# A change to a kernel

A Trainium2 kernel in raw Bass. Each change is traced through the code before it is run; then its result is given, and at the end why.

## The kernel

This version passes the check below. Parts that the changes do not touch are left out, as marked.

~~~python
from contextlib import ExitStack
import concourse.bass as bass
from concourse import mybir
F32 = mybir.dt.float32
F32R = mybir.dt.float32r
BF16 = mybir.dt.bfloat16
I32 = mybir.dt.int32
U32 = mybir.dt.uint32
ALU = mybir.AluOpType
ACT = mybir.ActivationFunctionType
AX_X = mybir.AxisListType.X
AX_XY = mybir.AxisListType.XY
# ... lines 13 to 36 left out
NE, EI, SI = 8, 176, 352
EW = 2 * KC * EI + 2 * E
# ... lines 39 to 41 left out
WN = NE * EW + SW
# ... lines 43 to 55 left out
        def sem(name):
            return ctx.enter_context(nc.semaphore(name))
# ... lines 58 to 62 left out
        m.at, m.sem = at, sem
# ... lines 64 to 93 left out
def qkv_stage(nc, m, a):
    at, sem, bank = m.at, m.sem, m.bank
# ... lines 96 to 99 left out
    NQ = E + 2 * P + P
    wraw = at("wqkv_raw", [P, KC, NQ], F32, b); b += KC * NQ * 4
    wh = at("wqkv_h", [P, KC, NQ], F32R, b); b += KC * NQ * 4
    wl = at("wqkv_l", [P, KC, NQ], F32R, b); b += KC * NQ * 4
# ... lines 104 to 171 left out
    def cut(act, tb):
        for u in range(3):
# ... lines 174 to 176 left out
            nc.scalar.activation(part[:, tb % 2, u, 0, :], rot[:, u, :], ACT.Copy).then_inc(part_hi, 1)
    def take_v(act, tb):
        act.wait_ge(v_ps, tb + 1)
        act.wait_ge(const_ready, 2)
        for i in range(TPB):
            nc.scalar.activation(m.VS[:, tb * TPB + i, :, 0:HD],
                                 bank[V_BANK[tb]][:, i * P:(i + 1) * P].rearrange("p (k d) -> p k d", k=KV),
                                 ACT.Copy).then_inc(v_out, 1)
    def low_parts(pool, tb):
        for u in range(3):
            pool.wait_ge(part_hi, 3 * tb + u + 1)
            nc.gpsimd.tensor_tensor(part[:, tb % 2, u, 1, :], rot[:, u, :], part[:, tb % 2, u, 0, :],
                                    ALU.subtract).then_inc(part_lo, 1)
    def rope(dve, tb):
# ... lines 191 to 206 left out
        nc.vector.tensor_tensor(rot[:, 0, :], prod[:, 0, :], prod[:, 1, :], ALU.subtract).then_inc(rot_ready, 1)
# ... lines 208 to 222 left out
    def project_scalar(act):
# ... lines 224 to 226 left out
        nc.scalar.activation(wh[:], wraw[:], ACT.Copy).then_inc(wh_ready, 1)
        def take_xt(g):
            for kc in range(KC):
                act.wait_ge(xt_ps, g * KC + kc + 1)
                nc.scalar.activation(m.xTh[:, kc, g * BLK:(g + 1) * BLK], bank[kc][:], ACT.Copy).then_inc(xt_hi, 1)
# ... lines 232 to 255 left out
    def project_gpsimd(pool):
# ... lines 257 to 270 left out
        nc.gpsimd.tensor_tensor(wl[:], wraw[:], wh[:], ALU.subtract).then_inc(w_ready, 1)
# ... lines 272 to 277 left out
    def project_vector(dve):
# ... lines 279 to 290 left out
        def low(g):
            for kc in range(KC):
                dve.wait_ge(xt_hi, g * KC + kc + 1)
                cols = slice(g * BLK, (g + 1) * BLK)
                nc.vector.tensor_tensor(m.xTl[:, kc, cols], bank[kc][:], m.xTh[:, kc, cols],
                                        ALU.subtract).then_inc(xt_lo, 1)
# ... lines 297 to 308 left out
    def project_tensor(pe):
# ... lines 310 to 319 left out
        def project_qk(tb):
# ... lines 321 to 324 left out
            for j in range(4):
# ... lines 326 to 329 left out
                mm = three(nc, bank[4 + j][:], [(wh[:, kc, j * P:(j + 1) * P], wl[:, kc, j * P:(j + 1) * P],
# ... lines 331 to 345 left out
    def project_v(pe, tb):
# ... lines 347 to 349 left out
        for i in range(TPB):
            tok = slice(tb * BLK + i * P, tb * BLK + (i + 1) * P)
            mm = three(nc, bank[V_BANK[tb]][:, i * P:(i + 1) * P],
                       [(m.xTh[:, kc, tok], m.xTl[:, kc, tok], wh[:, kc, 4 * P:], wl[:, kc, 4 * P:])
# ... lines 354 to 365 left out
def attention_stage(nc, m, a):
    at, sem, bank = m.at, m.sem, m.bank
# ... lines 368 to 399 left out
        sem(n) for n in ("lut_in", "idx_in", "lut_prod", "lut_add", "f_hi", "f_lo"))
# ... lines 401 to 406 left out
        sem(n) for n in ("o_out", "den_out", "den_in", "rden_ready", "rden_out", "rec_in", "norm_done"))
# ... lines 408 to 411 left out
    SP = bank[4:7]
# ... lines 413 to 450 left out
    def take_o(act, n):
# ... lines 452 to 455 left out
        nc.scalar.activation(osb[:, n % 2, :], OB[:], ACT.Copy).then_inc(o_done, 1)
# ... lines 457 to 464 left out
    with nc.Block() as block:
# ... lines 466 to 513 left out
        def low_part(pool, c):
            cols = slice(c * PIECE, (c + 1) * PIECE)
            if c == 0:
                pool.wait_ge(f_hi, 1)
                nc.gpsimd.tensor_tensor(m.wol[:], m.wo[:], m.woh[:], ALU.subtract).then_inc(f_lo, 1)
            pool.wait_ge(f_hi, c + 2)
            nc.gpsimd.tensor_tensor(m.fl[:, cols], wsum[:, c % 2, :], m.fh[:, cols], ALU.subtract).then_inc(f_lo, 1)
        def max_parts(pool, n):
# ... lines 522 to 528 left out
            nc.gpsimd.tensor_tensor(mpt[:, 1, :], mres[:, 0, :], mpt[:, 0, :], ALU.subtract).then_inc(mp_done, 1)
# ... lines 530 to 541 left out
        def take_high(act, c):
            cols = slice(c * PIECE, (c + 1) * PIECE)
            act.wait_ge(lut_add, (c + 1) * (LUT - 1))
            nc.scalar.activation(m.fh[:, cols], wsum[:, c % 2, :], ACT.Copy).then_inc(f_hi, 1)
        @block.scalar
        def _(act):
            m.project_scalar(act)
            for n in range(NG):
                if n == 2 or n >= 5 and n % 4 == 1:
                    if n == 2:
                        act.wait_ge(m.wo_in, 16)
                        nc.scalar.activation(m.woh[:], m.wo[:], ACT.Copy).then_inc(f_hi, 1)
# ... lines 554 to 683 left out
def ffn_stage(nc, m, a):
    at, sem, bank = m.at, m.sem, m.bank
# ... lines 686 to 709 left out
    m.raw1 = raw = at("w1_raw", [P, 6, KC, E], F32, b); b += 6 * KC * E * 4
    m.wh1 = wh = at("w1_h", [P, 4, KC, E], F32R, b); b += 4 * KC * E * 4
    m.wl1 = wl = at("w1_l", [P, 4, KC, E], F32R, b); b += 4 * KC * E * 4
# ... lines 713 to 724 left out
        sem(n) for n in ("t_w_in", "t_c_in", "t_const", "wc_ps", "t_wh", "t_wl"))
    m.stats, m.var, m.rstd, m.xa_ready, m.xb_ready = (sem(n) for n in ("t_stats", "t_var", "t_rstd", "t_xa", "t_xb"))
    ctx_hi, ctx_lo, gu_ps, silu_done, h_done, hi_done, lo_done, down_done, s_done = (
        sem(n) for n in ("ctx_hi", "ctx_lo", "gu_ps", "f_silu_done", "h_done", "hi_done", "lo_done", "down_done", "s_done"))
    gate_done, gs_done, x_done = sem("gate_done"), sem("gs_done"), sem("x_done")
    NQ = NI + 1
# ... lines 731 to 755 left out
    with nc.Block() as block:
        @block.sync
        def _(sp):
# ... lines 759 to 761 left out
            for j, n in enumerate(("wx_t", "ww", "wk", "wr", "wv", "wout")):
                sp.dma_start(raw[:, j, :, :], a[n].rearrange("(c p) n -> p c n", p=P)).then_inc(w_in, 16)
# ... lines 764 to 776 left out
        def _(pool):
# ... lines 778 to 781 left out
            for g in range(NB - 1):
                for i in range(2):
                    inverse_deviation(pool, m, g, i)
                if g == 0:
                    pool.wait_ge(wh_ready, 4)
                    nc.gpsimd.tensor_tensor(wl[:, 1:4, :, :], raw[:, 2:5, :, :], wh[:, 1:4, :, :], ALU.subtract).then_inc(wl_ready, 1)
                    nc.gpsimd.tensor_tensor(m.wol1[:], raw[:, 5, :, :], m.woh1[:], ALU.subtract).then_inc(wl_ready, 1)
        @block.scalar
        def _(act):
            last = slice((m.NPIECE - 1) * m.PIECE, m.NLUT)
            nc.scalar.activation(m.fh[:, last], m.wsum[:, (m.NPIECE - 1) % 2, :], ACT.Copy).then_inc(m.f_hi, 1)
            def cut_ctx(tb):
                act.wait_ge(m.norm_done, KC * (tb * BLK // S + 1))
                cols = slice(tb * BLK, (tb + 1) * BLK)
                nc.scalar.activation(ch[:, :, cols], m.ctxT[:, :, cols], ACT.Copy).then_inc(ctx_hi, 1)
            for tb in range(NB):
                for c, (i0, n) in enumerate(pieces):
# ... lines 799 to 807 left out
                    nc.scalar.activation(hh[0:n, k % 3, :], hf[0:n, k % 2, :], ACT.Copy).then_inc(hi_done, 1)
                    if tb == 0 and c >= NI - NB:
                        cut_ctx(c - NI + NB)
                    if tb == 1 and c < 4:
# ... lines 812 to 814 left out
                        nc.scalar.activation(wh[:, 1 + c, :, :] if c < 3 else m.woh1[:], raw[:, 2 + c, :, :],
                                             ACT.Copy).then_inc(wh_ready, 1)
                if tb == NB - 1:
                    act.wait_ge(wc_ps, 1)
                    nc.scalar.activation(wh[:, 0, :, :], wc_banks()[:, :, 0:E], ACT.Copy).then_inc(wh_ready, 1)
# ... lines 820 to 822 left out
        def _(dve):
            last = slice((m.NPIECE - 1) * m.PIECE, m.NLUT)
            dve.wait_ge(m.f_hi, m.NPIECE + 1)
            nc.vector.tensor_tensor(m.fl[:, last], m.wsum[:, (m.NPIECE - 1) % 2, :], m.fh[:, last], ALU.subtract).then_inc(m.f_lo, 1)
            def low_ctx(tb):
                cols = slice(tb * BLK, (tb + 1) * BLK)
                dve.wait_ge(ctx_hi, tb + 1)
                nc.vector.tensor_tensor(cl[:, :, cols], m.ctxT[:, :, cols], ch[:, :, cols],
                                        ALU.subtract).then_inc(ctx_lo, 1)
            for tb in range(NB):
                for c, (i0, n) in enumerate(pieces):
# ... lines 834 to 845 left out
                    nc.vector.tensor_tensor(hl[0:n, k % 3, :], hf[0:n, k % 2, :], hh[0:n, k % 3, :],
                                            ALU.subtract).then_inc(lo_done, 1)
# ... lines 848 to 855 left out
                if tb == NB - 1:
                    dve.wait_ge(wh_ready, 5)
                    nc.vector.tensor_tensor(wl[:, 0, :, :], wc_banks()[:, :, 0:E], wh[:, 0, :, :],
                                            ALU.subtract).then_inc(wl_ready, 1)
# ... lines 860 to 862 left out
        def _(pe):
# ... lines 864 to 872 left out
            def join_weights():
                pe.wait_ge(w_in, 16 * 6)
                s = slot_free(NB, 0)
                for i in range(KC):
                    for mc in range(KC):
                        mm = nc.tensor.matmul(bank[s + i][:, 0:E], raw[:, 0, mc, i * P:(i + 1) * P], raw[:, 1, mc, :],
# ... lines 879 to 940 left out
def norm(nc, dve, m, g, i):
    dve.wait_ge(m.rstd, 2 * g + i + 1)
    for j in range(TPB):
        n = g * TPB + j
        if i == 0:
            nc.vector.tensor_scalar(m.xa[:, j, :], m.x[:, n, :], m.mv1[:, n, 0:1], m.rstd1[:, n:n + 1],
                                    ALU.subtract, ALU.mult).then_inc(m.xa_ready, 1)
        else:
            nc.vector.tensor_scalar(m.xb[:, n, :], m.xa[:, j, :], m.mv2[:, j, 0:1], m.rstd2[:, j:j + 1],
                                    ALU.subtract, ALU.mult).then_inc(m.xb_ready, 1)
LH, LD = 4, 64
NCH = 2 * B
# ... lines 953 to 958 left out
HALVES = [1, 2, 4, 8, 16, 32, 64]
NL = 1 + len(HALVES)
# ... lines 961 to 963 left out
def time_mix_scales(nc, m):
    at, sem = m.at, m.sem
# ... lines 966 to 971 left out
    q_done, odd_zero, r_done, k_done, tot_done = (sem(n) for n in ("q_done", "odd_zero", "r_done", "k_done", "tot_done"))
    m.lev_ps, m.r_back = sem("lev_ps"), sem("r_back")
    m.q_done, m.odd_zero, m.r_done, m.k_done, m.tot_done = q_done, odd_zero, r_done, k_done, tot_done
# ... lines 975 to 983 left out
    def scale_k(pool, s, g):
# ... lines 985 to 991 left out
        if l >= 2:
            pool.wait_ge(k_done, (l - 2) * NCH + g + 1)
        nc.gpsimd.tensor_tensor(k[:, :, 0, :], k[:, :, 0, :],
                                t[:, :, 1].unsqueeze(2).broadcast_to([P, S // (2 * s), s]),
                                ALU.mult).then_inc(k_done, 1)
# ... lines 997 to 1037 left out
def time_mix_in_stage(nc, m, a):
    at, sem, bank = m.at, m.sem, m.bank
# ... lines 1040 to 1058 left out
    raw, wh, wl, cols3 = m.raw1, m.wh1, m.wl1, m.cols3
# ... lines 1060 to 1064 left out
    before = at("before", [P, P + NE], F32, b); b += (P + NE) * 4
# ... lines 1066 to 1088 left out
    m.raw = at("m_raw", [P, WN], F32, b); b += WN * 4
    assert b <= nc.sbuf_usable_end, b
    rt_done, exp_done, rk_ps, idx_done, ones_ready, table_in = (
        sem(n) for n in ("e_rt", "e_exp", "e_rk_ps", "e_idx", "e_ones", "e_table"))
    m.xr_ready, m.scat = sem("e_xr"), [sem(f"e_scat{i}") for i in range(NXR)]
    NSTEP, NIDX = 22, 15
    def routed_rows(dve, n):
        if n >= NXR:
            dve.wait_ge(m.scat[n % NXR], 16 * 2 * (n // NXR))
        nc.vector.tensor_scalar(m.xr[:, n % NXR, 0:E], m.x[:, n, :], m.mv1[:, n, 0:1], m.rstd1[:, n:n + 1],
                                ALU.subtract, ALU.mult).then_inc(m.xr_ready, 1)
# ... lines 1100 to 1108 left out
        sem(n) for n in names)
# ... lines 1110 to 1134 left out
    with nc.Block() as block:
# ... lines 1136 to 1158 left out
        def _(act):
            def out_b(g):
# ... lines 1161 to 1167 left out
                nc.scalar.activation(yh[:, :, g * BLK:(g + 1) * BLK], yf[:, g % 2, :, :], ACT.Copy).then_inc(yh_ready, 1)
            def out_a(g):
                for kc in range(KC):
# ... lines 1171 to 1173 left out
                    nc.scalar.activation(xt[:, kc, :], bank[kc], ACT.Copy).then_inc(xt_ready, 1)
# ... lines 1175 to 1199 left out
        def _(dve):
            def once_normed(g):
                if g >= 1:
                    dve.wait_ge(ta_ps, g * KC)
                for j in range(TPB):
                    n = g * TPB + j
                    nc.vector.tensor_scalar(xa[:, j, :], m.x[:, n, :], m.mv1[:, n, 0:1], m.rstd1[:, n:n + 1],
                                            ALU.subtract, ALU.mult).then_inc(xa_ready, 1)
            def low(g):
                dve.wait_ge(yh_ready, g + 1)
                cols = slice(g * BLK, (g + 1) * BLK)
                nc.vector.tensor_tensor(yl[:, :, cols], yf[:, g % 2, :, :], yh[:, :, cols],
                                        ALU.subtract).then_inc(yl_ready, 1)
            def wide(v):
                return v.unsqueeze(2).broadcast_to([P, NT, NE])
            def route(step):
# ... lines 1216 to 1225 left out
                elif step == 1:
                    ins = tt(rt["l"][:], rt["l"][:], wide(r1[:, 0, :]), ALU.subtract)
# ... lines 1228 to 1353 left out
        def _(pe):
# ... lines 1355 to 1381 left out
                        mm = nc.tensor.matmul(bank[7][:, n * NE:(n + 1) * NE], xt[:, kc, j * P:(j + 1) * P],
                                              m.gw[:, kc, :], start=(kc == 0), stop=(kc == KC - 1))
                mm.then_inc(lt_ps, 1)
            def sum_tiles():
                pe.wait_ge(rt_done, 17)
                pe.wait_ge(lt_out, 1)
                pe.wait_ge(table_in, 16 * 6)
                pe.wait_ge(ones_ready, 1)
                nc.tensor.matmul(bank[7][:, 2 * P:3 * P], rt["e"][:].rearrange("p n e -> p (n e)"), ones[:], start=True,
                                 stop=True).then_inc(rk_ps, 1)
            def count_before():
                pe.wait_ge(idx_done, 1)
                nc.tensor.matmul(bank[7][:, 0:NT * NE], tri[:], rt["e"][:].rearrange("p n e -> p (n e)"), start=True,
                                 stop=False)
                nc.tensor.matmul(bank[7][:, 0:NT * NE], sums[:], before[:, 0:P], start=False, stop=True)
                nc.tensor.matmul(bank[7][:, NT * NE:NT * NE + NE], sums[:], before[:, P:], start=True, stop=True
                                 ).then_inc(rk_ps, 1)
            def project(g, first, end):
                cols = slice(g * BLK, (g + 1) * BLK)
                pe.wait_ge(yl_ready, g + 1)
                if g == 0:
                    pe.wait_ge(m.gs_done, NB)
                for i, (kind, c) in enumerate(ITEMS[first:end], first):
                    k = g * NIT + i
                    if k >= RING:
                        pe.wait_ge(act_out if taken_by(ITEMS[(k - RING) % NIT][0]) == "act" else dve_out, order(k - RING))
                    if kind == "v":
                        for j in range(2):
                            tok = slice(g * BLK + (2 * c + j) * P, g * BLK + (2 * c + j + 1) * P)
                            mm = three(nc, rbank(k)[:, j * E:(j + 1) * E],
                                       [(yh[:, kc, tok], yl[:, kc, tok], wh[:, 3, kc, :], wl[:, 3, kc, :])
                                        for kc in range(KC)])
                    else:
                        w = "wkr".index(kind)
                        ch = slice(c * P, (c + 1) * P)
                        mm = three(nc, rbank(k), [(wh[:, w, kc, ch], wl[:, w, kc, ch], yh[:, kc, cols], yl[:, kc, cols])
                                                  for kc in range(KC)])
                    mm.then_inc(pr_ps, 1)
            turn_b(0)
            turn_a(0)
            turn_b(1)
            project(0, 0, 2)
            logits(0)
            turn_a(1)
            project(0, 2, 4)
            logits(1)
            turn_a(2)
            project(0, 4, 6)
            logits(2)
            project(0, 6, NIT)
            turn_b(2)
            project(1, 0, 2)
            turn_a(3)
            project(1, 2, 3)
            logits(3)
            project(1, 3, NIT)
            turn_b(3)
            project(2, 0, 1)
            sum_tiles()
            project(2, 1, 3)
            count_before()
            project(2, 3, NIT)
            project(3, 0, NIT)
def time_mix_stage(nc, m, a):
    at, sem, bank = m.at, m.sem, m.bank
    b = m.p3
    A = [at(f"A{g}", [P, NS, CH], F32, b + g * NS * CH * 4) for g in range(NCH)]; b += NCH * NS * CH * 4
    R2 = [at(f"recept2_{g}", [P, NH, S], F32, m.raw_at + g * NH * S * 4) for g in range(NCH)]
    m.R2 = R2
    AD = [at(f"AD{g}", [P, NS, QB], F32, b + g * NS * QB * 4) for g in range(NCH)]
    Q, TOT, b = m.Q, m.TOT, m.tot_end
    kT = [at(f"kT{i}", [P, NC, P], F32, b + i * NC * P * 4) for i in range(2)]; b += 2 * NC * P * 4
    ST = [at(f"state{i}", [P, NC, LD], F32, b + i * NC * LD * 4) for i in range(2)]; b += 2 * NC * LD * 4
    yl = at("ty_l", [P, KC, T], F32R, m.base + KC * T * 4)
    masks = at("masks", [P, SMALL + 1, QB], I32, b); b += (SMALL + 1) * QB * 4
    diag = at("diag", [P, QB], F32, b); b += QB * 4
# ... lines 1458 to 1464 stand in the diff
    m.s = at("s_tok", [P, NT, E], F32, m.base + 2 * KC * T * 4)
    names = ("mask_in", "a_zero", "lev_take", "ad_put", "kt_ps", "kt_done", "u_ps", "st_done", "ty_ps", "tyh_done", "tyl_done",
             "so_ps", "so_done")
    (mask_in, a_zero, lev_take, ad_put, kt_ps, kt_done, u_ps, st_done, ty_ps, tyh_done, tyl_done, so_ps, so_done) = (
        sem(n) for n in names)
    m.xa1 = at("m_xa", [P, TPB, E], F32, m.base + 3 * KC * T * 4)
    m.wl = at("m_l", [P, WN], F32R, m.raw_at)
    m.wh = at("m_h", [P, WN], F32R, m.p3)
    m.e_xa, m.e_wh, m.e_wl = sem("e_xa"), sem("e_wh"), sem("e_wl")
    def once_normed(dve, g):
        for j in range(TPB):
            n = g * TPB + j
            nc.vector.tensor_scalar(m.xa1[:, j, :], m.x[:, n, :], m.mv1[:, n, 0:1], m.rstd1[:, n:n + 1],
                                    ALU.subtract, ALU.mult).then_inc(m.e_xa, 1)
    SHARED = slice(NE * EW, WN)
# ... lines 1480 to 1489 stand in the diff
    def both_heads(l, g):
        return bank[(l * NCH + g) % 4 * 2].rearrange("p (c h q) -> p c h q", h=NH, q=QB)
    with nc.Block() as block:
        @block.sync
        def _(sp):
            sp.dma_start(masks[:], a["masks"]).then_inc(mask_in, 16)
            sp.dma_start(diag[:], a["diag"]).then_inc(mask_in, 16)
            sp.dma_start(m.raw[:, SHARED], a["experts_w"][:, SHARED]).then_inc(raw_in, 16)
            sp.wait_ge(lev_ps, (SMALL + 1) * NCH)
            sp.wait_ge(r_back, NH * NCH)
            for i in range(2):
                c = slice(i * NE * EW // 2, (i + 1) * NE * EW // 2)
                sp.dma_start(m.raw[:, c], a["experts_w"][:, c]).then_inc(raw_in, 16)
            sp.wait_ge(raw_in, 48)
        @block.gpsimd
        def _(pool):
            nc.gpsimd.memset(heads[:], 0.0).then_inc(heads_ready, 1)
            pool.wait_ge(heads_ready, 1)
            for h in range(NH):
                nc.gpsimd.memset(heads[h * LD:(h + 1) * LD, h:h + 1], 1.0).then_inc(heads_ready, 1)
                pool.wait_ge(heads_ready, 2 + h)
            for g in range(KC, NCH):
                m.zero_odd(pool, g)
            for g in range(KC, NCH):
                m.pair_decays(pool, 1, g)
                m.scale_k(pool, 1, g)
            for s in HALVES[1:]:
                for g in range(NCH):
                    m.pair_decays(pool, s, g)
                for g in range(NCH):
# ... lines 1520 to 1527 stand in the diff
            nc.scalar.activation(yh[:, ct, bb * S:(bb + 1) * S], m.psum[:, 2 * (g % 2):2 * (g % 2) + 2, :]
# ... lines 1529 to 1535 stand in the diff
                    other = slice((1 - h) * LD, (2 - h) * LD)
                    nc.scalar.activation(R2[g][other, h, :], m.ident1[other, 0:1].broadcast_to([LD, S]), ACT.Copy,
                                         scale=0.0).then_inc(r2_zero, 1)
            for g in range(NCH):
                act.wait_ge(r_done, NCH + g + 1)
                for h in range(NH):
                    rows = slice(h * LD, (h + 1) * LD)
                    nc.scalar.activation(R2[g][rows, h, :], group(m.R, g)[rows, :], ACT.Copy).then_inc(r2_in, 1)
            for g in range(NCH):
                act.wait_ge(lev_ps, 2 * ((g + 2) % NCH + 1))
                nc.scalar.activation(A[g][:].rearrange("p n t -> p (n t)"), m.ident1[:, 0:1].broadcast_to([P, NS * CH]),
                                     ACT.Copy, scale=0.0).then_inc(a_zero, 1)
            for g in range(NCH):
                act.wait_ge(r_done, SMALL * NCH + g + 1)
                for h in range(NH):
                    rows = slice(h * LD, (h + 1) * LD)
                    nc.scalar.activation(group(m.R, g)[rows, :], R2[g][rows, h, :], ACT.Copy).then_inc(r_back, 1)
            for g in range(NCH):
                act.wait_ge(a_zero, g + 1)
                act.wait_ge(lev_take, SMALL * NCH + g + 1)
                for q in range(4):
                    r = slice(QB * q, QB * (q + 1))
                    nc.scalar.activation(A[g][r, :, r], AD[g][r, :, :], ACT.Copy).then_inc(ad_put, 1)
            for g in range(NCH):
                act.wait_ge(kt_ps, g + 1)
                if g >= 2:
# ... lines 1562 to 1579 stand in the diff
            bb, ct = divmod(g, KC)
            v = slice(bb * S, (bb + 1) * S)
            nc.vector.tensor_tensor(yl[:, ct, v], m.psum[:, 2 * (g % 2):2 * (g % 2) + 2, :].rearrange("p b c -> p (b c)"),
# ... lines 1583 to 1588 stand in the diff
                    dve.wait_ge(lev_ps, 2 * g + l + 1)
                    w = bank[2 * g + l][:, 0:NS].unsqueeze(2).broadcast_to([P, NS, QB])
                    if l == 0:
                        nc.vector.tensor_tensor(AD[g][:], w, diag[:].unsqueeze(1).broadcast_to([P, NS, QB]),
                                                ALU.mult).then_inc(lev_take, 1)
                    else:
                        dve.wait_ge(lev_take, 2 * g + 1)
                        nc.vector.copy_predicated(AD[g][:], masks[:, 1, :].unsqueeze(1).broadcast_to([P, NS, QB]),
                                                  w).then_inc(lev_take, 1)
                    return
                dve.wait_ge(lev_ps, k + 1)
                ps = lbanks(l, g)
                if l <= SMALL:
                    dve.wait_ge(lev_take, k - NCH + 1)
                    for h in range(NH):
                        mm = nc.vector.copy_predicated(AD[g][:, h * NC:(h + 1) * NC, :],
                                                       masks[:, l, :].unsqueeze(1).broadcast_to([P, NC, QB]),
                                                       both_heads(l, g)[:, :, h, :])
                    mm.then_inc(lev_take, 1)
                elif l == SMALL + 1:
                    dve.wait_ge(a_zero, g + 1)
                    nc.vector.tensor_copy(A[g][0:QB, :, QB:2 * QB], ps[0:QB, :, 0:QB])
                    nc.vector.tensor_copy(A[g][2 * QB:3 * QB, :, 3 * QB:], ps[2 * QB:3 * QB, :, 0:QB]
                                          ).then_inc(lev_take, 1)
                else:
                    nc.vector.tensor_copy(A[g][0:2 * QB, :, 2 * QB:], ps[0:2 * QB]).then_inc(lev_take, 1)
            for g in range(KC, NCH):
                m.multiply(dve, 0, g)
                m.scale_r(dve, 0, g)
                m.multiply(dve, 1, g)
            dve.wait_ge(mask_in, 16 * 2)
            for g in range(NCH):
                m.scale_r(dve, 1, g)
                take_level(0, g)
                take_level(1, g)
            for l in range(2, NL):
                for g in range(NCH):
                    m.scale_r(dve, l, g)
                    take_level(l, g)
            dve.wait_ge(tot_done, 4 * NCH)
            dve.wait_ge(k_done, 4 * NCH)
            for n in range(NXR):
                m.routed_rows(dve, n)
            for g in range(NCH):
                dve.wait_ge(u_ps, g + 1)
                u = bank[6 + g % 2]
                if g >= 2:
                    dve.wait_ge(ty_ps, g - 1)
                if g == 0:
                    dve.wait_ge(tot_done, NCH * len(HALVES))
                nc.vector.tensor_copy(ST[g % 2][:, 1, :], u[:, 0:LD]).then_inc(st_done, 1)
                for c in range(1, NC - 1):
# ... lines 1641 to 1665 stand in the diff
                k = l * NCH + g
                if k >= 4:
                    pe.wait_ge(lev_take, k - 3 if k < NL * NCH - 2 else k - 1)
                if l >= 1:
                    pe.wait_ge(r_done, (l - 1) * NCH + g + 1)
                if l >= 2:
                    pe.wait_ge(k_done, (l - 2) * NCH + g + 1)
                kk, rr, ps = group(m.K, g), group(m.R, g), lbanks(l, g)
                if l == 2:
                    pe.wait_ge(r2_in, NH * (g + 1))
                    pe.wait_ge(r2_zero, NH * (g + 1))
                if l == SMALL + 1:
                    pe.wait_ge(r_back, NH * (g + 1))
                if l <= SMALL:
                    for c in range(NC):
                        for q in range(4):
                            t = c * CH + q * QB
                            mm = nc.tensor.matmul(both_heads(l, g)[QB * q:QB * (q + 1), c, :, :], kk[:, t:t + QB],
                                                  R2[g][:, :, t:t + QB], start=True, stop=True)
                    mm.then_inc(lev_ps, 1)
                    return
                for n in range(NS):
                    h, c = divmod(n, NC)
                    ch = slice(h * LD, (h + 1) * LD)
                    if l == SMALL + 1:
                        for q in (0, 2):
                            t = c * CH + q * QB
                            mm = nc.tensor.matmul(ps[QB * q:QB * (q + 1), n, 0:QB], kk[ch, t:t + QB],
                                                  rr[ch, t + QB:t + 2 * QB], start=True, stop=True)
                    else:
                        t = c * CH
                        mm = nc.tensor.matmul(ps[0:2 * QB, n, :],
                                              kk[ch, t:t + 2 * QB], rr[ch, t + 2 * QB:t + CH], start=True, stop=True)
                mm.then_inc(lev_ps, 1)
            def turn_k(g):
                pe.wait_ge(k_done, (NL - 2) * NCH + g + 1)
                if g >= 1:
                    pe.wait_ge(kt_done, g)
                else:
                    pe.wait_ge(lev_take, (NL - 1) * NCH)
                for c in range(NC):
                    mm = nc.tensor.transpose(bank[4 + c // 4][:, c % 4 * P:(c % 4 + 1) * P],
                                             group(m.K, g)[:, c * CH:(c + 1) * CH], m.ident1[:])
                mm.then_inc(kt_ps, 1)
            def update(g):
                bb, ct = divmod(g, KC)
                pe.wait_ge(kt_done, g + 1)
                if g >= 2:
                    pe.wait_ge(st_done, (g - 1) * (NC - 1))
                for c in range(NC - 1):
                    for h in range(NH):
                        ch = slice(h * LD, (h + 1) * LD)
                        mm = nc.tensor.matmul(bank[6 + g % 2][ch, c * LD:(c + 1) * LD], kT[g % 2][:, c, ch],
                                              m.V[:, bb * NC + c, ct * P + h * LD:ct * P + (h + 1) * LD],
                                              start=True, stop=True)
                mm.then_inc(u_ps, 1)
            def output(g):
                bb, ct = divmod(g, KC)
                pe.wait_ge(st_done, (g + 1) * (NC - 1))
                pe.wait_ge(ad_put, 4 * (g + 1))
                pe.wait_ge(r_done, (NL - 1) * NCH + g + 1)
                if g >= 2:
                    pe.wait_ge(tyl_done, g - 1)
                def out(c, h):
                    return m.psum[h * LD:(h + 1) * LD, 2 * (g % 2) + c // 4, c % 4 * CH:(c % 4 + 1) * CH]
                for c in range(NC):
                    for h in range(NH):
                        mm = nc.tensor.matmul(out(c, h), m.V[:, bb * NC + c, ct * P + h * LD:ct * P + (h + 1) * LD],
                                              A[g][:, h * NC + c, :], start=True, stop=(c == 0))
                    for h in range(NH if c else 0):
                        ch = slice(h * LD, (h + 1) * LD)
                        mm = nc.tensor.matmul(out(c, h), ST[g % 2][ch, c, :], group(m.R, g)[ch, c * CH:(c + 1) * CH],
                                              start=False, stop=True)
                mm.then_inc(ty_ps, 1)
            def out_product(i):
                for n in range(2 * i, 2 * i + 2):
# ... lines 1742 to 1758 left out
            for l in range(2, NL - 1):
                for g in range(NCH):
                    level(l, g)
            level(NL - 1, 0)
            level(NL - 1, 1)
            turn_k(0)
            level(NL - 1, 2)
            turn_k(1)
            level(NL - 1, 3)
# ... lines 1768 to 1770 left out
            pe.wait_ge(lev_take, NL * NCH)
# ... lines 1772 to 1789 left out
def experts_stage(nc, m, a):
    at, sem, bank = m.at, m.sem, m.bank
# ... lines 1792 to 1801 left out
    wh, wl = m.wh, m.wl
# ... lines 1803 to 1829 left out
        sem(n) for n in names)
# ... lines 1831 to 1834 left out
    NQ = NSC + 1
# ... lines 1836 to 1846 left out
    with nc.Block() as block:
# ... lines 1848 to 1879 left out
        def _(act):
            def high_x(g):
                s = slot(g * NQ)
                for kc in range(KC):
# ... lines 1884 to 1886 left out
                    nc.scalar.activation(xh[:, g % 2, kc, :], bank[s + kc], ACT.Copy).then_inc(xh_ready, 1)
# ... lines 1888 to 1894 left out
            def high(tb, c):
# ... lines 1896 to 1903 left out
                nc.scalar.activation(hh[0:n, k % 3, :], hf[0:n, k % 3, :], ACT.Copy).then_inc(hi_done, 1)
            def keep_shared(tb):
                act.wait_ge(down_done, (tb + 1) * NSC)
                nc.scalar.activation(so[:, tb * TPB:(tb + 1) * TPB, :], m.psum[:, 4:8, 0:E], ACT.Copy).then_inc(so_done, 1)
            def routed(i):
# ... lines 1909 to 1913 left out
                if 0 <= i - 1 < NTL:
# ... lines 1915 to 1918 left out
                    nc.scalar.activation(hth[:, j % 2, :, :], bank[4 + j % 2][:, 0:2 * P].rearrange("p (c t) -> p c t", c=2),
                                         ACT.Copy).then_inc(hth_done, 1)
                if 0 <= i - 2 < NTL:
# ... lines 1922 to 1927 left out
                    nc.scalar.activation(yo[:, j % 4, :], bank[6 + j % 2][:, 0:E], ACT.Copy, scale=wt[:, j:j + 1]
                                         ).then_inc(yo_done, 1)
                if 0 <= i + 2 < NTL:
# ... lines 1931 to 1934 left out
                    nc.scalar.activation(xth[:, j % 2, :, :], bank[j % 2][:, 0:E].rearrange("p (c t) -> p c t", c=KC),
                                         ACT.Copy).then_inc(xth_done, 1)
# ... lines 1937 to 1961 left out
        def _(dve):
            def low_x(g):
                s = slot(g * NQ)
                for kc in range(KC):
# ... lines 1966 to 1968 left out
                    nc.vector.tensor_tensor(xl[:, g % 2, kc, :], bank[s + kc], xh[:, g % 2, kc, :],
                                            ALU.subtract).then_inc(xl_ready, 1)
# ... lines 1971 to 1979 left out
            def low_h(tb, c):
# ... lines 1981 to 1985 left out
                nc.vector.tensor_tensor(hl[0:n, k % 3, :], hf[0:n, k % 3, :], hh[0:n, k % 3, :],
                                        ALU.subtract).then_inc(lo_done, 1)
            def routed(i):
# ... lines 1989 to 1996 left out
                if 0 <= i - 1 < NTL:
# ... lines 1998 to 2001 left out
                    nc.vector.tensor_tensor(htl[:, j % 2, :, :], bank[4 + j % 2][:, 0:2 * P].rearrange("p (c t) -> p c t", c=2),
                                            hth[:, j % 2, :, :], ALU.subtract).then_inc(htl_done, 1)
                if 0 <= i + 2 < NTL:
# ... lines 2005 to 2008 left out
                    nc.vector.tensor_tensor(xtl[:, j % 2, :, :], bank[j % 2][:, 0:E].rearrange("p (c t) -> p c t", c=KC),
                                            xth[:, j % 2, :, :], ALU.subtract).then_inc(xtl_done, 1)
# ... lines 2011 to 2079 left out
        def _(pe):
            def slot_free(q):
                if q >= 2:
                    tb, i = divmod(q - 2, NQ)
                    if i == 0:
                        pe.wait_ge(xl_ready, KC * (tb + 1))
                    else:
                        pe.wait_ge(h_done, tb * NSC + i)
                return slot(q)
            def turn(g):
                s = slot_free(g * NQ)
                pe.wait_ge(xa_ready, TPB * (g + 1))
                for kc in range(KC):
                    for i in range(TPB):
                        mm = nc.tensor.transpose(bank[s + kc][:, i * P:(i + 1) * P], xa[:, i, kc * P:(kc + 1) * P],
                                                 m.ident1[:])
                    mm.then_inc(t_ps, 1)
            def up(tb, c):
                s = slot_free(tb * NQ + 1 + c)
                if c == 0:
                    pe.wait_ge(xl_ready, KC * (tb + 1))
                for w in range(2):
                    mm = three(nc, bank[s + w][0:SC[c][1], :],
                               [(wgu(wh, w, kc, c), wgu(wl, w, kc, c), xh[:, tb % 2, kc, :], xl[:, tb % 2, kc, :])
                                for kc in range(KC)])
                mm.then_inc(gu_ps, 1)
            def down(tb, c):
                k = tb * NSC + c
                n = SC[c][1]
                pe.wait_ge(lo_done, k + 1)
                if c == 0 and tb >= 1:
                    pe.wait_ge(so_done, tb)
                for j in range(TPB):
                    tok = slice(j * P, (j + 1) * P)
                    mm = three(nc, bank[4 + j][:, 0:E], [(hh[0:n, k % 3, tok], hl[0:n, k % 3, tok], wdn(wh, c), wdn(wl, c))],
                               start=(c == 0), stop=(c == NSC - 1))
                mm.then_inc(down_done, 1)
            def turn_x(j):
                pe.wait_ge(xs_in[j % 4], 16 * (j // 4 + 1))
                if j >= 2:
                    pe.wait_ge(xtl_done, j - 1)
                for kc in range(KC):
                    mm = nc.tensor.transpose(bank[j % 2][:, kc * P:(kc + 1) * P], xs[:, j % 4, kc * P:(kc + 1) * P], m.ident1[:])
                mm.then_inc(t1_ps, 1)
            def gate_up(j, e):
                pe.wait_ge(xtl_done, j + 1)
                if j >= 2:
                    pe.wait_ge(hr_done, j - 1)
                mm = three(nc, bank[2 + j % 2][:, 0:2 * EI],
                           [(xth[:, j % 2, kc, :], xtl[:, j % 2, kc, :], wh[:, bass.ds(e + kc * 2 * EI, 2 * EI)],
                             wl[:, bass.ds(e + kc * 2 * EI, 2 * EI)]) for kc in range(KC)])
                mm.then_inc(gur_ps, 1)
            def turn_h(j):
                pe.wait_ge(hr_done, j + 1)
                if j >= 2:
                    pe.wait_ge(htl_done, j - 1)
                for c in range(2):
                    mm = nc.tensor.transpose(bank[4 + j % 2][:, c * P:(c + 1) * P], hr[:, j % 2, c * P:(c + 1) * P], m.ident1[:])
                mm.then_inc(t2_ps, 1)
            def down_r(j, e):
                pe.wait_ge(htl_done, j + 1)
                if j >= 2:
                    pe.wait_ge(yo_done, j - 1)
                mm = three(nc, bank[6 + j % 2][:, 0:E],
                           [(hth[0:n, j % 2, c, :], htl[0:n, j % 2, c, :],
                             wh[0:n, bass.ds(e + 2 * KC * EI + c * E, E)], wl[0:n, bass.ds(e + 2 * KC * EI + c * E, E)])
                            for c, n in ((0, P), (1, EI - P))])
                mm.then_inc(dnr_ps, 1)
            def shared(tb):
                for c in range(NSC):
                    up(tb, c)
                down(tb, 0)
                if tb + 1 < NB:
                    turn(tb + 1)
                for c in range(1, NSC):
                    down(tb, c)
            turn(0)
            shared(0)
# ... lines 2158 to 2165 stand in the diff
                    at_expert[i] = pe.value_load(m.tile_w[0:1, i:i + 1], min_val=0, max_val=(NE - 1) * EW)
                    gate_up(i, at_expert[i])
                if 0 <= i - 1 < NTL:
                    turn_h(i - 1)
                if 0 <= i - 2 < NTL:
                    down_r(i - 2, at_expert[i - 2])
                if 0 <= i + 2 < NTL:
                    turn_x(i + 2)
            pe.wait_ge(xtl_done, NTL)
            pe.wait_ge(hr_done, NTL)
            pe.wait_ge(yo_done, NTL)
            pe.wait_ge(htl_done, NTL)
            for tb in range(1, NB):
                shared(tb)
def kernel(**inputs):
    import numpy as np
    import concourse.bacc as bacc
    from concourse.bass_utils import run_bass_kernel_spmd
    i = {n: np.asarray(v) for n, v in inputs.items()}
    def rows(*arrays):
        return np.concatenate(arrays, 0)
    def columns(v):
        return v.reshape(KC, P).T
    q_rows = [(u * HALF + d) * HEADS + h for u in range(2) for h in range(HEADS) for d in range(HALF)]
    k_rows, k_rows_turned = ([((u + turn) % 2 * HALF + d) * KV + kv for kv in range(KV) for u in range(2)
                              for d in range(HALF)] for turn in range(2))
    v_rows = [d * KV + kv for kv in range(KV) for d in range(HD)]
    freq = np.float32(1.0) / np.float32(10000.0) ** (np.arange(HALF, dtype=np.float32) * np.float32(2.0) / np.float32(HD))
    angle = np.arange(S, dtype=np.float32)[:, None] * freq[None, :]
    cos = np.tile(np.cos(angle).T, (P // HALF, 1))
    sin = np.tile(np.sin(angle).T, (P // HALF, 1))
    sin_k = sin.copy()
    sin_k.reshape(KV, 2, HALF, S)[:, 0] *= -1
    masks = np.zeros((P, SMALL + 1, QB), np.int32)
    u, t = (np.arange(P) % QB)[:, None], np.arange(QB)[None, :]
    for level in range(SMALL):
        h = 1 << level
        masks[:, level + 1, :] = (u // (2 * h) == t // (2 * h)) & (u % (2 * h) < h) & (t % (2 * h) >= h)
    def gap(v, n):
        return np.zeros((n, v.shape[1]), v.dtype)
    down_idx = i["L0_ffn_down_idx"].T
    def by_part(w, n):
        return rows(w, gap(w, n * P - w.shape[0])).reshape(n, P, w.shape[1]).transpose(1, 0, 2).reshape(P, n * w.shape[1])
    pieces = []
    for gate, up, down in [(*(i[f"L1_ffn_expert_{n}"][e] for n in ("gate", "up", "down")),) for e in range(NE)] + [
            (i["L1_ffn_shared_gate"], i["L1_ffn_shared_up"], i["L1_ffn_shared_down"])]:
        pieces += [by_part(rows(gate, up).T, KC), by_part(down.T, (down.shape[1] + P - 1) // P)]
    experts_w = np.concatenate(pieces, 1)
    upto = np.arange(NE)[:, None] >= np.arange(NE)[None, :]
    tri8 = np.tile(rows(upto, upto & ~np.eye(NE, dtype=bool)).astype(np.float32).reshape(1, -1) * P, (P, 1))
    p = np.arange(P)
    tile, expert = p // NE, p % NE
    before = np.concatenate([(tile[:, None] < tile[None, :]) & (expert[:, None] == expert[None, :]),
                             expert[:, None] == np.arange(NE)[None, :]], 1).astype(np.float32)
    marks = np.zeros((P, NT, 4), np.float32)
    marks[:, :, 0] = np.arange(NT)[None, :] * P + p[:, None]
    slot = (np.arange(NTL)[None, :] * P + p[:, None]).astype(np.float32)
    unused = np.zeros((P, NTL, 4), np.float32)
    unused[:, :, 0], unused[:, :, 3] = T + slot, -1.0
    arrays = dict(
        x=i["L0_attn_x"].reshape(T, E), ident=np.eye(P, dtype=np.float32),
        wqkv=rows(i["L0_attn_W_Q"][q_rows], i["L0_attn_W_K"][k_rows], i["L0_attn_W_K"][k_rows_turned],
                  i["L0_attn_W_V"][v_rows]).T,
        cos=cos, sin=sin, sink=sin_k, wo=i["L0_attn_W_O"].T, lut=i["L0_ffn_lut"],
        gu_idx=rows(i["L0_ffn_gate_idx"], i["L0_ffn_up_idx"]).T,
        down_idx=rows(down_idx, gap(down_idx, NI * P - INTER)),
        wx_t=i["L1_attn_Wx"].T, ww=i["L1_attn_Ww"], wk=i["L1_attn_Wk"], wr=i["L1_attn_Wr"], wv=i["L1_attn_Wv"],
        wout=i["L1_attn_Wout"], gamma=columns(i["L1_attn_gamma"]), beta=columns(i["L1_attn_beta"]),
        bw=columns(i["L1_attn_bw"]), masks=masks, diag=(u == t).astype(np.float32),
        gate_w_t=i["L1_ffn_gate_w"].T, rank=np.tile(np.arange(NE, 0, -1, dtype=np.float32), (P, 1)), experts_w=experts_w,
        tri=np.triu(np.ones((P, P), np.float32), 1), tri8=tri8,
        tile_at=np.tile(np.arange(NTL, dtype=np.float32) * P, (P, 1)), before=before, marks=marks.reshape(P, -1),
        unused=unused.reshape(P, -1), own_at=slot)
    arrays = {n: np.ascontiguousarray(v) for n, v in arrays.items()}
    nc = bacc.Bacc("TRN2", target_bir_lowering=False, num_devices=1)
    a = {n: nc.dram_tensor(n, v.shape, mybir.dt.from_np(v.dtype), kind="ExternalInput").ap()
# ... lines 2242 to 2246 left out
~~~

## The check

Each version is built for the chip and then run in the instruction-level simulator with its race detector on. The run must end, and the outputs must be finite and agree with the reference within bounds. A version can fail by a data race, a semaphore race, a deadlock, NaN or inf, wrong values, a read of memory that it has not written, or a refusal by the build. The simulator fills memory that was never written with NaN and refuses most reads of bytes that still belong to an earlier tile. The race detector takes semaphore waits and drains, with what follows from them, as order. Queue order serves between TensorE's matmuls and transposes, except in the row-tile case below; on another engine it does not order a compute instruction's write after an earlier compute instruction's read, whatever the distance. It also counts as data races, when nothing orders them, two engines on one PSUM bank and 32-partition quadrant, reads included; two matmuls from different row tiles of one tiling mode into one bank and quadrant; and two Pool instructions in which different Q7 cores both read or both write the same 16 partitions, the cores being counted from each operand's start partition. A wait on an engine's compute instruction covers its earlier compute instructions. Most reads of SBUF or PSUM bytes last written under another tensor's name are refused, padding included.

## Change 1, to the kernel above

~~~diff
--- before.py
+++ after.py
@@ -1458,7 +1458,7 @@
     heads = at("heads", [P, NH], F32, b); b += 32
     assert b <= m.rt_at, b
     raw_in = sem("e_w_in")
-    m.w_hi, m.w_lo_dve, m.w_lo_pool = sem("w_hi"), sem("w_lo_dve"), sem("w_lo_pool")
+    m.w_hi, m.w_lo = sem("w_hi"), sem("w_lo")
     heads_ready, r2_zero, r2_in = sem("heads_ready"), sem("r2_zero"), sem("r2_in")
     q_done, r_done, k_done, tot_done, lev_ps, r_back = m.q_done, m.r_done, m.k_done, m.tot_done, m.lev_ps, m.r_back
     yh = at("ty_h", [P, KC, T], F32R, m.base)
@@ -1480,10 +1480,7 @@
     def expert(e):
         return slice(e * EW, (e + 1) * EW)
     m.once_normed = once_normed
-    def low_w(pool, e):
-        pool.wait_ge(m.w_hi, e + 1)
-        pool.tensor_tensor(m.wl[:, expert(e)], m.raw[:, expert(e)], m.wh[:, expert(e)], ALU.subtract).then_inc(m.w_lo_pool, 1)
-    m.low_w = low_w
+    ORDER = (NE - 1, *range(NE - 1))
     def lbanks(l, g):
         j = g % (4 if l < NL - 1 else 2) * 2
         return m.psum[:, j:j + 2, :].rearrange("p b (n q) -> p (b n) q", q=2 * QB)
@@ -1520,8 +1517,6 @@
                     m.scale_k(pool, s, g)
             for n in range(NT):
                 m.send_rows(pool, n)
-            for e in range(1, NE, 2):
-                m.low_w(pool, e)
         def take_y(act, g):
             act.wait_ge(ty_ps, g + 1)
             bb, ct = divmod(g, KC)
@@ -1529,7 +1524,8 @@
                                  .rearrange("p b c -> p (b c)"), ACT.Copy).then_inc(tyh_done, 1)
         @block.scalar
         def _(act):
-            def high_w(e):
+            def high_w(i):
+                e = ORDER[i]
                 nc.scalar.activation(m.wh[:, expert(e)], m.raw[:, expert(e)], ACT.Copy).then_inc(m.w_hi, 1)
             for g in range(NCH):
                 for h in range(NH):
@@ -1562,18 +1558,25 @@
                     act.wait_ge(u_ps, g - 1)
                 nc.scalar.activation(kT[g % 2][:], m.psum[:, 4:6, :].rearrange("p b (n c) -> p (b n) c", c=P),
                                      ACT.Copy).then_inc(kt_done, 1)
+                if g == 1:
+                    act.wait_ge(raw_in, 16)
+                    act.wait_ge(ad_put, 4 * NCH)
+                    act.wait_ge(k_done, (NL - 1) * NCH)
+                    nc.scalar.activation(m.wh[:, SHARED], m.raw[:, SHARED], ACT.Copy).then_inc(m.e_wh, 1)
                 if g >= 2:
                     take_y(act, g - 2)
-            act.wait_ge(raw_in, 48)
-            high_w(0)
-            high_w(1)
+                if g == 2:
+                    act.wait_ge(raw_in, 48)
+                    high_w(0)
+                    high_w(1)
+            high_w(2)
+            high_w(3)
             take_y(act, NCH - 2)
+            high_w(4)
+            high_w(5)
             take_y(act, NCH - 1)
-            act.wait_ge(ad_put, 4 * NCH)
-            act.wait_ge(k_done, (NL - 1) * NCH)
-            nc.scalar.activation(m.wh[:, SHARED], m.raw[:, SHARED], ACT.Copy).then_inc(m.e_wh, 1)
-            for e in range(2, NE):
-                high_w(e)
+            high_w(6)
+            high_w(7)
         def low_y(dve, g):
             dve.wait_ge(tyh_done, g + 1)
             dve.wait_ge(kt_ps, NCH)
@@ -1583,6 +1586,11 @@
                                     yh[:, ct, v], ALU.subtract).then_inc(tyl_done, 1)
         @block.vector
         def _(dve):
+            def low_w(i):
+                e = ORDER[i]
+                dve.wait_ge(m.w_hi, i + 1)
+                nc.vector.tensor_tensor(m.wl[:, expert(e)], m.raw[:, expert(e)], m.wh[:, expert(e)],
+                                        ALU.subtract).then_inc(m.w_lo, 1)
             def take_level(l, g):
                 k = l * NCH + g
                 if l <= 1:
@@ -1641,25 +1649,27 @@
                     dve.wait_ge(st_done, g * (NC - 1) + c)
                     nc.vector.scalar_tensor_tensor(ST[g % 2][:, c + 1, :], ST[g % 2][:, c, :], TOT[128][:, g, c:c + 1],
                                                    u[:, c * LD:(c + 1) * LD], ALU.mult, ALU.add).then_inc(st_done, 1)
+                if g == 1:
+                    dve.wait_ge(m.e_wh, 1)
+                    nc.vector.tensor_tensor(m.wl[:, SHARED], m.raw[:, SHARED], m.wh[:, SHARED],
+                                            ALU.subtract).then_inc(m.e_wl, 1)
                 if g >= 1:
                     low_y(dve, g - 1)
                     for n in range(NXR + (g - 1) * 3, NXR + g * 3):
                         m.routed_rows(dve, n)
+                if g >= 2:
+                    low_w(2 * g - 4)
+                    low_w(2 * g - 3)
             low_y(dve, NCH - 1)
             for n in range(NXR + (NCH - 1) * 3, NT):
                 m.routed_rows(dve, n)
             m.once_normed(dve, 0)
-            dve.wait_ge(m.e_wh, 1)
-            nc.vector.tensor_tensor(m.wl[:, SHARED], m.raw[:, SHARED], m.wh[:, SHARED], ALU.subtract).then_inc(m.e_wl, 1)
             for n in range(0, NT, 2):
                 dve.wait_ge(so_ps, n // 2 + 1)
                 nc.vector.tensor_copy(m.s[:, n:n + 2, :], bank[4 + n // 2 % 4].rearrange("p (n e) -> p n e", n=2)
                                       ).then_inc(so_done, 1)
                 if n % 4 == 2:
-                    e = n // 4 * 2
-                    dve.wait_ge(m.w_hi, e + 1)
-                    nc.vector.tensor_tensor(m.wl[:, expert(e)], m.raw[:, expert(e)], m.wh[:, expert(e)],
-                                            ALU.subtract).then_inc(m.w_lo_dve, 1)
+                    low_w(4 + n // 4)
         @block.tensor
         def _(pe):
             def level(l, g):
@@ -2158,8 +2168,7 @@
             pe.wait_ge(so_done, 1)
             pe.wait_ge(xl_ready, KC * 2)
             pe.wait_ge(h_done, NSC)
-            pe.wait_ge(m.w_lo_dve, NE // 2)
-            pe.wait_ge(m.w_lo_pool, NE // 2)
+            pe.wait_ge(m.w_lo, NE)
             at_expert = {}
             for i in range(-2, NTL + 2):
                 if 0 <= i < NTL:
~~~

### Trace

1. The diff, in order.
   - Semaphores: `w_lo_dve` and `w_lo_pool` become one `w_lo`.
   - `low_w` on Pool is removed, and `ORDER = (7, 0, 1, ..., 6)` is added.
   - Pool's loop over experts 1, 3, 5, 7 is removed.
   - `high_w(i)` now takes `e = ORDER[i]`.
   - ScalarE: the SHARED cut into `m.wh` moves to g == 1 behind a new `act.wait_ge(raw_in, 16)`. `high_w` 0 and 1 move to g == 2 behind `raw_in` 48, and the others go between the last two `take_y` calls.
   - VectorE: a new `low_w(i)` on `w_lo`. SHARED low moves to g == 1, `low_w(2g-4)` and `low_w(2g-3)` run at g = 2 and 3, and `low_w(4 + n // 4)` runs in the output loop.
   - TensorE, experts stage: the two waits become `w_lo >= NE`.

2. Counts. VectorE runs `low_w` 0 and 1 at g = 2, then 2 and 3 at g = 3. With NT = 16, n = 2, 6, 10, 14 give 4, 5, 6, 7. That is eight increments, equal to `pe.wait_ge(m.w_lo, NE)`. `w_hi` also gets eight, all from ScalarE, and `dve.wait_ge(m.w_hi, i + 1)` follows the issue order 0..7. `ORDER` is used by both sides, so the i-th increment belongs to the expert being read. No use of the removed names is left in the printed lines.

3. Does an early `high_w` overwrite a live A or AD? `m.wh` starts at `m.p3`, as A does. EW = 4·176 + 512 = 1216 words, or 4864 bytes per expert. A[g] is 16·128·4 = 8192 bytes. AD[g] is 2048 bytes, from offset 32768 to 40960 for all four.
   - i = 0 is expert 7, 34048..38912, inside AD. ScalarE reads AD in the `ad_put` copies, and `act.wait_ge(ad_put, 4 * NCH)` at g == 1 waits for all 16.
   - i = 1 is expert 0, 0..4864, in A[0]. `take_y(act, 0)` has just waited `ty_ps >= 1`, which ends `output(0)`.
   - i = 2 and 3 are experts 1 and 2, 4864..14592, in A[0] and A[1]. `take_y(1)` at g = 3 waited `ty_ps >= 2`.
   - i = 4 and 5 are experts 3 and 4, 14592..24320, below the end of A[2] at 24576. `take_y(2)` precedes them.
   - i = 6 and 7 are experts 5 and 6, 24320..34048, in A[2], A[3] and AD. `take_y(3)` precedes them.
   The order was chosen for this overlap, and it closes.

4. Does the earlier SHARED write at g == 1 hit live data? NE·EW·4 = 38912 is its start, so it begins in AD[3] and runs past 40960. The AD part is closed by `ad_put` 16. What follows AD (Q or TOT) is placed by lines left out. `act.wait_ge(k_done, (NL - 1) * NCH)` covers Pool's scaling of K. VectorE's later reads of `TOT[128]` would be exposed only if that tile lay there, which the printed lines do not show. This stays undecided.

5. Source and destination of the low parts. `m.wl` is at `m.raw_at`. If `m_raw` sits there too, as SP's wait on `r_back` before loading over R2 suggests, then `low_w` subtracts in place. It does so only after `w_hi` says ScalarE has read that expert's `m.raw`. Each expert is a disjoint slice, so the raw bytes of the others keep their name. SHARED low waits `e_wh`, so the same holds there. R2 is 32768 bytes and ends below SHARED's 38912, so loading SHARED early does not touch R2.

6. Can the new waits close a cycle? VectorE at g = 1 waits `e_wh`. ScalarE gives it after `kt_ps >= 2`, `raw_in`, `ad_put` and `k_done`, none of which needs VectorE's g = 1 tail. ScalarE at g = 2 takes `take_y(0)`, which needs `output(0)` and so `st_done >= 7` from VectorE g = 0. VectorE at g = 2 waits `w_hi` 2, issued by ScalarE at g = 2 once `raw_in` is 48. At g = 3 it waits `w_hi` 4, after ScalarE's `take_y(1)`, which needs `st_done` 14 from VectorE g = 1. The middle of TensorE's stage is left out, but no cycle appears in the printed lines.

7. Is `act.wait_ge(raw_in, 16)` a sound wait for the SHARED load? SP issues:
   `sp.dma_start(m.raw[:, SHARED], ...).then_inc(raw_in, 16)`, then `sp.wait_ge(lev_ps, (SMALL + 1) * NCH)` and `sp.wait_ge(r_back, NH * NCH)`, then two more `dma_start` calls, each `.then_inc(raw_in, 16)`. The only wait SP makes on `raw_in` is the final 48.
   Before the change the consumer waited for the full 48, which only all three together can reach. Now the threshold is 16 out of 48.

8. Does anything order the first load's completion before the second is issued? `lev_ps` comes from TensorE matmuls, and `r_back` from ScalarE copies of R2 into R. Neither depends on `raw_in`. So loads 2 and 3 may be issued with load 1 still in flight.

9. Could ScalarE's wait always be met before loads 2 and 3 start? With `SMALL` = 5, SP needs `lev_ps >= 24`. By g == 1 ScalarE has itself issued all eight `r_back` copies, and `kt_ps >= 2` follows TensorE's level 7 work, so `lev_ps` is already past 24. SP is then free to issue both loads before ScalarE reaches the wait, and nothing in the printed lines holds it.

10. What may the value 16 mean then? The Trainium skill (DMA: Bandwidth & Descriptors) states that each SDMA engine posts its own +1, that completion is not FIFO per issuing engine, and that with two DMAs in flight on one semaphore a wait for 16 can be filled by the later one's early completions. So `raw_in >= 16` can be met by a mix of increments from the three loads while some SHARED rows have not landed. Being on one SP queue does not help. The ScalarE read of `m.raw[:, SHARED]` is then also not ordered after its write, but the root is the wait that different increments can meet.

11. Other places. The later `raw_in >= 48` is the full sum and is sound. The new VectorE operands are in SBUF with an F32R output, the same form as the removed instruction. Pool loses only the `w_hi` waits that went with its block. TensorE's `w_lo` covers both halves of the old pair.

12. Weighing. The reordering of experts over A and AD closes by `ty_ps` and `ad_put`, and the counts match. The fault is the partial threshold of 16 on `raw_in` with three unordered DMAs on it, visible in printed lines at g == 1, before any expert is cut. It does not depend on hidden layout. The forecast is a semaphore race reported at that wait. Less likely, it is reported as a data race on the SHARED bytes.

Verdict before the run: it fails with a semaphore race (chance of passing: 14 in 100).

### Result

The version failed with a semaphore race.

~~~text
SemaphoreRace: Activation (I-9137) waits for semaphore $187 e_w_in >= 16, which can be met by SP (I-8811) (incremented it to 16) and also by SP (I-8815) (incremented it to 48): on hardware the wait may pass after either.
~~~

## Trying a fix

Steps 7 to 10 found it: `e_w_in` is `raw_in`, I-9137 is the SHARED cut's `act.wait_ge(raw_in, 16)`, and SP's I-8811 and I-8815 are loads sharing that count. The repair must finish the SHARED load before SP issues either expert load.

~~~diff
--- before.py
+++ after.py
@@ -1495,4 +1495,5 @@
             sp.wait_ge(lev_ps, (SMALL + 1) * NCH)
             sp.wait_ge(r_back, NH * NCH)
+            sp.wait_ge(raw_in, 16)
             for i in range(2):
                 c = slice(i * NE * EW // 2, (i + 1) * NE * EW // 2)
~~~

With SP waiting for 16 first, only the SHARED load can supply those increments; the expert loads' increments come after them. The 48 waits still need every load. No cycle arises, since the SHARED load depends on neither later wait. The remaining risk is step 4: the early SHARED cut may overlap tiles after AD that VectorE still reads, such as Q or TOT, which the first fault could have hidden. A pass is more likely than not. Chance of passing: 76 in 100.

The patched version passed the check.

The run confirms that SP's `raw_in >= 16` removes the race and that the early SHARED cut shows no second fault in the check; the patched version was not run on a chip. The patch cures the fault: ScalarE's wait of 16 now stands for the SHARED load alone. It gives up the freedom to issue the two expert loads while the SHARED load is still in flight. The forecast's worry over Q or TOT was a guess at left-out placements. The try's "must" was too strict: a semaphore of its own for the SHARED load would also keep the expert loads from filling that wait.

## Why change 1 failed

An increment that a wait for a count does not include is safe when it is ordered after that wait, or after the increments that the wait counted. The message shows the rule at work, and the expert loads met neither condition. In the original kernel ScalarE waited only for 48, which needs all three loads.

A chip could be harmed (not run). The Trainium skill (DMA: Bandwidth & Descriptors) says up to 16 engines each post +1 and finish independently, and reports stale data when two DMAs in flight shared a semaphore. The SHARED cut could then read rows that had not landed.

The trace in hindsight. Step 1 holds a false statement, on which the verdict did not rest: it puts the remaining `high_w` calls between the last two `take_y` calls, but 2 and 3 come before both, 4 and 5 between them, and 6 and 7 after both. Steps 7 to 10 decided it. The recount holds: `lev_ps` 24, `r_back` 8, `w_lo` 8, expert slices of 4864 bytes, expert 7 at 34048 to 38912, AD at 32768 to 40960. Step 3 used shapes whose definitions are left out. Step 4 stayed open on the placement of Q and TOT, and step 6 on the left-out middle of TensorE's stage. The patched version keeps the early SHARED cut and the same expert order, so the check finds no fault in either there.

To carry over. When a change adds a wait for part of the total on a semaphore that several instructions increment, check that each increment which the wait does not count is ordered after that wait, or after the increments that it counts. If one is ordered after neither, treat the partial count as ambiguous, even when all the increments come from DMAs on one queue.
